# A change to a kernel

A Trainium2 kernel in raw Bass. Each change is traced through the code before it is run; then its result is given, and at the end why.

## The inputs

From the reference program:

~~~python
kernel_name = 'mk_sandwich_d1_jaxref_r4_ac2704'
_drawn_inputs = setup_inputs
def setup_inputs(seed: int=0):
    np.random.seed(seed)
    _w = jnp.asarray
    def _L0_attn_setup():
        import jax, jax.numpy as jnp
        import numpy as np
        DIM = 256
        HEADS = 16
        EPS = 1e-12
        key = jax.random.key(seed)
        ks = jax.random.split(key, 6)
        b, n, dim, h = (2, 512, DIM, HEADS)
        x = jax.random.normal(ks[0], (b, n, dim), dtype=jnp.float32)
        w_qkv = jax.random.normal(ks[1], (3 * dim, dim), dtype=jnp.float32) / np.sqrt(dim)
        w_out = jax.random.normal(ks[2], (dim, dim), dtype=jnp.float32) / np.sqrt(dim)
        b_out = jax.random.normal(ks[3], (dim,), dtype=jnp.float32) * 0.02
        norm_g = jnp.ones((1, h, 1, 1), dtype=jnp.float32)
        norm_b = jnp.zeros((1, h, 1, 1), dtype=jnp.float32)
        return {'x': x, 'w_qkv': w_qkv, 'w_out': w_out, 'b_out': b_out, 'norm_g': norm_g, 'norm_b': norm_b}
    _L0_attn_in = _L0_attn_setup()
    def _L0_ffn_setup():
        import jax, jax.numpy as jnp
        import numpy as np
        B, SEQ, DIM = (2, 1024, 256)
        E, S = (8, 128)
        HID = 4 * DIM
        SCALE = DIM ** 0.5
        def rmsnorm(x, gamma):
            n = jnp.linalg.norm(x, axis=-1, keepdims=True)
            return x / jnp.maximum(n, 1e-12) * SCALE * gamma
        key = jax.random.key(seed)
        ks = jax.random.split(key, 4)
        w_init = lambda k, shape: jax.random.normal(k, shape, dtype=jnp.float32) * 0.02
        return {'x': jax.random.normal(ks[0], (B, SEQ, DIM), dtype=jnp.float32), 'norm_gamma': jnp.ones((DIM,), jnp.float32), 'slot_norm_gamma': jnp.ones((DIM,), jnp.float32), 'slot_embeds': jax.random.normal(ks[1], (E, S, DIM), dtype=jnp.float32), 'w1': w_init(ks[2], (E, DIM, HID)), 'b1': jnp.zeros((E, HID), jnp.float32), 'w2': w_init(ks[3], (E, HID, DIM)), 'b2': jnp.zeros((E, DIM), jnp.float32)}
    _L0_ffn_in = _L0_ffn_setup()
    _d = {'L0_attn_x': _L0_attn_in['x'], 'L0_attn_w_qkv': _L0_attn_in['w_qkv'], 'L0_attn_w_out': _L0_attn_in['w_out'], 'L0_attn_b_out': _L0_attn_in['b_out'], 'L0_attn_norm_g': _L0_attn_in['norm_g'], 'L0_attn_norm_b': _L0_attn_in['norm_b'], 'L0_ffn_norm_gamma': _L0_ffn_in['norm_gamma'], 'L0_ffn_slot_norm_gamma': _L0_ffn_in['slot_norm_gamma'], 'L0_ffn_slot_embeds': _L0_ffn_in['slot_embeds'], 'L0_ffn_w1': _L0_ffn_in['w1'], 'L0_ffn_b1': _L0_ffn_in['b1'], 'L0_ffn_w2': _L0_ffn_in['w2'], 'L0_ffn_b2': _L0_ffn_in['b2']}
    _x0 = _d['L0_attn_x']
    _d['L0_attn_x'] = jax.random.normal(jax.random.fold_in(jax.random.key(seed), 1), (8, 512, 256), dtype=_x0.dtype)
    del _x0
    return _d
def setup_inputs(seed=0):
    import zlib
    import numpy as np
    out = dict(_drawn_inputs(seed))
    spreads = {'L0_attn_norm_g': (1.0, 0.2),
     'L0_attn_norm_b': (0.0, 0.1),
     'L0_ffn_norm_gamma': (1.0, 0.2),
     'L0_ffn_slot_norm_gamma': (1.0, 0.2),
     'L0_ffn_b1': (0.0, 0.1),
     'L0_ffn_b2': (0.0, 0.1)}
    factors = {'L0_attn_b_out': 4.533}
    for name, (base, spread) in spreads.items():
        noise = np.random.default_rng([zlib.crc32(name.encode()), seed]).standard_normal(out[name].shape)
        drawn = base * np.exp(spread * noise) if base else spread * noise
        out[name] = jnp.asarray(drawn.astype(out[name].dtype))
    for name, factor in factors.items():
        out[name] = (out[name] * factor).astype(out[name].dtype)
    return out
~~~

## The kernel

This version passes the check below. Parts that the changes do not touch are left out, as marked.

~~~python
from contextlib import ExitStack
import concourse.bass as bass
from concourse import mybir
from concourse.bass import ds
F32 = mybir.dt.float32
F32R = mybir.dt.float32r
ALU = mybir.AluOpType
ACT = mybir.ActivationFunctionType
AX = mybir.AxisListType
def attention_then_soft_moe(nc, x, wqkv_t, wout_t, bout, norm_g, norm_b, gamma, slot_gamma,
                            slots_in, w1, b1, w2, b2, identity, head_mask, head_pick, out):
    P = 128
    B, N, D = x.shape
    E, _, HID = w1.shape
    S = slots_in.shape[1]
    NT = N // P
    KD = D // P
    KH = HID // P
    HALVES = 2
    EH = E // HALVES
    BH = B // HALVES
    HALF = BH * S
    DZ = D + 2
    HPT = head_pick.shape[1]
    RING = 4
    XRING = 4
    LN_EPS = 1e-5
    NORM_EPS = 1e-12
    ROOT_D = float(D) ** 0.5
    PASSES = [(0, 0), (0, 1), (1, 0)]
    assert S == P and N == 512 and D == 256 and B == 8 and E == 8 and HALF == 512
    x2_dram = nc.dram_tensor("x2_scratch", [B, N, D], F32, kind="Internal").ap()
    comb_dram = nc.dram_tensor("combine_scratch", [B, E, P, N], F32, kind="Internal").ap()
    def token_tiles(ap):
        return ap.rearrange("b (t p) d -> p (b t) d", p=P)
# ... lines 36 to 39 left out
    with ExitStack() as ctx:
        def sem(name):
            return ctx.enter_context(nc.semaphore(name))
        def sb_in(scope):
            return lambda name, shape, dt=F32: scope.enter_context(nc.sbuf_tensor(name, shape, dt))
# ... lines 45 to 84 left out
            def of_stage(*dims):
                nonlocal at
                size = dims[0] * dims[1]
                at += size
                return stage[:, at - size:at].rearrange("p (a b) -> p a b", a=dims[0])
# ... lines 90 to 147 left out
            def of_parity(q):
                w1_r.append(sb(f"w1_r{q}", [P, 2, KD, HID], F32R))
                w2_r.append(sb(f"w2_r{q}", [P, 2, KH, D], F32R))
# ... lines 151 to 166 left out
        bank = [ctx.enter_context(nc.psum_tensor(f"bank{i}", [P, 512], F32)) for i in range(8)]
# ... lines 168 to 225 left out
        qT_in_psum = sem("qT_in_psum")
        qT_ready = sem("qT_ready")
        gq_in_psum = sem("gq_in_psum")
        qGq_ready = sem("qGq_ready")
        o_in_psum = sem("o_in_psum")
        norm_in_psum = sem("norm_in_psum")
        norm_clamped = sem("norm_clamped")
        norm_rooted = sem("norm_rooted")
        norm_inverted = sem("norm_inverted")
        o_scaled = sem("o_scaled")
        oT_in_psum = sem("oT_in_psum")
        oT_hi = sem("oT_hi")
        oT_split = sem("oT_split")
        proj_in_psum = sem("proj_in_psum")
        proj_ready = sem("proj_ready")
        p_squared = sem("p_squared")
        p_std = sem("p_std")
        p_rstd = sem("p_rstd")
        x2_ready = sem("x2_ready")
        x2_squared = sem("x2_squared")
        y_rooted = sem("y_rooted")
        y_step = sem("y_step")
        y_scaled = sem("y_scaled")
        y_ready = sem("y_ready")
        y_hi = sem("y_hi")
        y_split = sem("y_split")
        yT_in_psum = sem("yT_in_psum")
        yT_hi = sem("yT_hi")
        yT_ready = sem("yT_ready")
        logits_in_psum = sem("logits_in_psum")
        logits_kept = sem("logits_kept")
        disp_exp = sem("disp_exp")
        disp_inv = sem("disp_inv")
        disp_normed = sem("disp_normed")
        dispT_in_psum = sem("dispT_in_psum")
        disp_hi = sem("disp_hi")
        disp_split = sem("disp_split")
        slots_in_psum = sem("slots_in_psum")
        slots_ready = sem("slots_ready")
        run_min_step = sem("run_min_step")
        min_in_psum = sem("min_in_psum")
        tok_min_ready = sem("tok_min_ready")
        diag_ready = sem("diag_ready")
        shift_in_psum = sem("shift_in_psum")
        comb_shifted = sem("comb_shifted")
        comb_exp = sem("comb_exp")
        w_hi = [sem(f"w{n}_hi") for n in (1, 2)]
        w_split = [sem(f"w{n}_split") for n in (1, 2)]
        sl_hi = sem("sl_hi")
        sl_split = sem("sl_split")
        h_in_psum = sem("h_in_psum")
        h_act = sem("h_act")
        h_hi = sem("h_hi")
        h_split = sem("h_split")
        eo_steps = sem("eo_steps")
        eo_ready = sem("eo_ready")
        eo_padded = sem("eo_padded")
        eor_hi = sem("eor_hi")
        eor_split = [sem(f"eor_split{h}") for h in range(HALVES)]
        comb_hi = sem("comb_hi")
        comb_split = sem("comb_split")
        comb_used = sem("comb_used")
        pad_set = sem("pad_set")
        w2_summed = sem("w2_summed")
        w2_centred = sem("w2_centred")
        b2_summed = sem("b2_summed")
        b2_centred = sem("b2_centred")
        mix_squared = sem("mix_squared")
        mix_rooted = sem("mix_rooted")
        mix_inverted = sem("mix_inverted")
        out_ready = sem("out_ready")
        end_mixed = sem("end_mixed")
        end_squared = sem("end_squared")
        end_rooted = sem("end_rooted")
        end_inverted = sem("end_inverted")
        end_ready = sem("end_ready")
        end_stored = sem("end_stored")
        N_CONSTS = 7
        N_BIAS = 2
        N_WARM = 11
        PAIRS = B // 2
        ROUND_AT = [4, 6, 10, 12]
        REST_AT = [5, 7, 12, 14]
        SUM_AT, MEAN_AT, CENTRE_AT = (3, 4), 5, (6, 8)
        BEGUN = 3
        OUT_ROW_AT = [(B - 3, 3), (B - 3, 5), (B - 2, 1), (B - 2, 3), (B - 2, 5), (B - 1, 1), (B - 1, 3), (B - 1, 5)]
        def attention_finished(eng):
            eng.wait_ge(proj_ready, B)
            eng.wait_ge(snT_ready, KD * HALVES)
        def last_front_finished(eng):
            eng.wait_ge(heads_in_psum, B)
            eng.wait_ge(xn_split, B)
        def is_batch(b, n):
            return isinstance(b, int) and b == n
        def neg_logits(b, m):
            return neg_lt0[:, m // 2, m % 2, :] if is_batch(b, 0) else neg_lt[:, m, :]
        def dispatch(b, m):
            return disp0[:, m % RING // 2, m % 2, :] if is_batch(b, 0) else disp[:, m % RING, :]
        def dispatch_cols(b, m):
            return [(neg_max0 if is_batch(b, 0) else neg_max)[:, m:m + 1],
                    (z_disp0 if is_batch(b, 0) else z_disp)[:, m:m + 1],
                    (rz_disp0 if is_batch(b, 0) else rz_disp)[:, m:m + 1]]
        def weights_finished(eng):
            eng.wait_ge(slots_ready, B * HALVES * KD)
            eng.wait_ge(comb_exp, B * E)
            for r in range(RING):
                eng.wait_ge(comb_stored[r], 16 * B * E // RING)
        def experts_finished(eng):
            eng.wait_ge(eo_steps, E * HALVES * KH)
            eng.wait_ge(eo_ready, E * HALVES)
        def alone(eng):
            eng.nop(nofuse=True)
        def x_rows(b, t, n):
            return xin[:, ds((b % XRING) * NT + t, n), :]
        def weight_half(q, n, c):
            parts, raw = ((w1_r[q], w1_raw), (w2_r[q], w2_raw))[n]
            size = raw.shape[1] // 2
            rows = slice(c * size, (c + 1) * size)
            return raw[:, rows], parts[:, 0, rows], parts[:, 1, rows]
        def eo_rows(b):
            return slots_eo[:].rearrange("p (e f) n -> p e (f n)", f=HALVES)[:, :, ds(b * D, D)]
        def rest_of_eo(eng, b, u, h):
            eng.wait_ge(eor_hi, b * HALVES + h + 1)
            if not (isinstance(b, int) and b < 2):
                eng.wait_ge(comb_used, (b - 1) * E)
            alone(eng)
            es = slice(h * EH, (h + 1) * EH)
            eng.tensor_tensor(eo_r[u][:, 1, es, 0:D], eo_rows(b)[:, es], eo_r[u][:, 0, es, 0:D].bitcast(F32),
                              ALU.subtract).then_inc(eor_split[h], 1)
        def y_of(b):
            return y[:, ds(b % 2, 1)].rearrange("p a t d -> p (a t) d")
        block = ctx.enter_context(nc.Block())
        @block.sync
        def _(sp):
            def load_x(b):
                sp.dma_start(xin[:, ds((b % XRING) * NT, NT), :], x_v[:, ds(b * NT, NT), :]).then_inc(x_loaded, 16)
            for c in range(2):
                rows = slice(c * NT // 2, (c + 1) * NT // 2)
                sp.dma_start(xin[:, rows, :], x_v[:, rows, :]).then_inc(first_loaded[c], 16)
            sp.dma_start(ident[:], identity).then_inc(ident_loaded, 16)
            wqkv_v = wqkv_t.rearrange("(k p) o -> p k o", p=P)
            sp.dma_start(wqkvT[:, :, 0:D], wqkv_v[:, :, 0:D]).then_inc(wq_loaded, 16)
            sp.dma_start(wqkvT[:, :, D:3 * D], wqkv_v[:, :, D:3 * D]).then_inc(wkv_loaded, 16)
            for c in range(2):
                sp.wait_ge(first_loaded[c], 16)
            load_x(1)
            sp.dma_start(woutT[:], wout_t.rearrange("(k p) o -> p k o", p=P)).then_inc(wout_loaded, 16)
            sp.dma_start(mask[:], head_mask).then_inc(consts_loaded, 16)
            sp.dma_start(head_sel[:], head_pick).then_inc(consts_loaded, 16)
            sp.dma_start(g_col[:], norm_g).then_inc(consts_loaded, 16)
            sp.dma_start(b_col[:], norm_b).then_inc(consts_loaded, 16)
            sp.dma_start(bout_bc[:], bout.to_broadcast([P, D])).then_inc(consts_loaded, 16)
            sp.dma_start(gam[:], gamma).then_inc(consts_loaded, 16)
            sp.dma_start(sgam[:], slot_gamma).then_inc(consts_loaded, 16)
            sp.dma_start(se, slots_in.rearrange("e s d -> s e d")).then_inc(se_loaded, 16)
            def store_x2(b):
                sp.wait_ge(x2_ready, (b + 1) * NT)
                sp.dma_start(x2_v[:, ds(b * NT, NT), :], proj[:]).then_inc(x2_stored, 16)
            for b in (2, 3):
                sp.wait_ge(x_loaded, 16 * (b - 1))
                load_x(b)
            sp.dma_start(b1_sb[:], b1).then_inc(bias_loaded, 16)
            sp.dma_start(b2_bc[:], b2.to_broadcast([P, E, D])).then_inc(bias_loaded, 16)
            with sp.Fori(4, B) as b:
                sp.wait_ge(x_loaded, 16 * (b - 1))
                alone(sp)
                store_x2(b - 4)
                load_x(b)
            def load_x2(b):
                sp.dma_start(x2[:], x2_v[:, ds(b * NT, NT), :]).then_inc(x2_loaded, 16)
            sp.wait_ge(x2_stored, 16 * (B - 4))
            load_x2(0)
            for b in (B - 4, B - 3):
                store_x2(b)
            sp.wait_ge(y_ready, 1)
            load_x2(1)
            store_x2(B - 2)
            attention_finished(sp)
            sp.wait_ge(x2_stored, 16 * (B - 1))
            def load_weights(e):
                sp.dma_start(w1_raw, w1_v[:, ds(e * KD, KD), :]).then_inc(w_loaded, 16)
                sp.dma_start(w2_raw, w2_v[:, ds(e * KH, KH), :]).then_inc(w_loaded, 16)
            def store_combine(b, m):
                sp.wait_ge(comb_exp, b * E + m + 1)
                sp.dma_start(comb_v[:, ds(b * E + m, 1), :], comb[:, m % RING:m % RING + 1, :])\
                    .then_inc(comb_stored[m % RING], 16)
            def reload_and_store(b):
                sp.wait_ge(y_ready, b + 1)
                load_x2(b + 1)
                for m in range(E):
                    store_combine(b - 1, m)
            with sp.Fori(1, BH) as b:
                reload_and_store(b)
            store_x2(B - 1)
            reload_and_store(BH)
            sp.wait_ge(x2_squared, B * NT)
            sp.wait_ge(x2_stored, 16 * B)
            load_weights(0)
            with sp.Fori(BH + 1, B - 1) as b:
                reload_and_store(b)
            for b in (B - 2, B - 1):
                for m in range(E):
                    store_combine(b, m)
            weights_finished(sp)
            with sp.Fori(1, E) as e:
                for n in range(2):
                    sp.wait_ge(w_split[n], 2 * e)
                load_weights(e)
            for n in range(2):
                sp.wait_ge(w_split[n], 2 * E)
            def load_combine(b, u):
                sp.dma_start(comb_in[u], comb_v[:, ds(b * E, E), :]).then_inc(comb_loaded[u], 16)
            def load_residual(b, u):
                sp.dma_start(x2_d[:, u], x2_v[:, ds(b * NT, NT), :]).then_inc(x2d_loaded[u], 16)
            def store_out(b, u):
                sp.wait_ge(out_ready, b + 1)
                sp.dma_start(out_v[:, ds(b * NT, NT), :], mix[:, u]).then_inc(out_stored[u], 16)
            load_combine(0, 0)
            sp.wait_ge(h_in_psum, E * HALVES * KH)
            load_combine(1, 1)
            experts_finished(sp)
            for u in range(2):
                load_residual(u, u)
            def next_combine(b, u):
                sp.wait_ge(comb_split, (b + 1) * E)
                load_combine(b + 2, u)
            def store_and_reload(b, u):
                store_out(b, u)
                load_residual(b + 2, u)
            next_combine(0, 0)
            next_combine(1, 1)
            store_and_reload(0, 0)
            with sp.Fori(1, PAIRS - 1) as it:
                for u in range(2):
                    next_combine(2 * it + u, u)
                    store_and_reload(2 * it + u - 1, 1 - u)
            store_and_reload(B - 3, 1)
            store_out(B - 2, 0)
            for t in range(NT):
                sp.wait_ge(end_ready, t + 1)
                at = (B - 1) * NT + t
                sp.dma_start(out_v[:, at:at + 1, :], mix[:, 1, t:t + 1, :]).then_inc(end_stored, 16)
            for u in range(2):
                sp.wait_ge(out_stored[u], 16 * (PAIRS - u))
            sp.wait_ge(end_stored, 16 * NT)
            sp.wait_ge(x2_stored, 16 * B)
            for r in range(RING):
                sp.wait_ge(comb_stored[r], 16 * B * E // RING)
        @block.gpsimd
        def _(pool):
            for k in range(KD):
                pool.wait_ge(wout_summed, k + 1)
                nc.gpsimd.tensor_scalar(woutT[:, k, :], woutT[:, k, :], w_mean[:, k:k + 1], None, ALU.subtract)\
                    .then_inc(wout_centred, 1)
            pool.wait_ge(bout_summed, 1)
            nc.gpsimd.tensor_scalar(bout_bc[:], bout_bc[:], b_mean[:], None, ALU.subtract).then_inc(bout_centred, 1)
            pool.wait_ge(se_step, 4)
            for h in range(HALVES):
                for n in range(h * EH, (h + 1) * EH):
                    last = nc.gpsimd.tensor_scalar(se[:, n, :], se[:, n, :], se_scale[:, n:n + 1], 1.0,
                                                   ALU.mult, ALU.mult)
                last.then_inc(se_normed, 1)
            def normalise_dispatch(b, m):
                pool.wait_ge(disp_inv, b * E + m + 1)
                alone(pool)
                nc.gpsimd.tensor_scalar(dispatch(b, m), dispatch(b, m), dispatch_cols(b, m)[2], 1.0,
                                        ALU.mult, ALU.mult).then_inc(disp_normed, 1)
            def rest_of_y(b, k):
                pool.wait_ge(y_hi, b * KD + k + 1)
                alone(pool)
                cols = slice(k * P, (k + 1) * P)
                nc.gpsimd.tensor_tensor(y_r[:, 1, :, cols], y_of(b)[:, :, cols], y_r[:, 0, :, cols].bitcast(F32),
                                        ALU.subtract).then_inc(y_split, 1)
            def centre_out_rows(j):
                pool.wait_ge(w2_summed, j + 1)
                nc.gpsimd.tensor_scalar(w2_raw[:, j, :], w2_raw[:, j, :], w2_mean[:, j:j + 1], None, ALU.subtract)\
                    .then_inc(w2_centred, 1)
            def weights_of(b, centre=False):
                for m in range(E):
                    if m in (4, 6):
                        rest_of_y(b, m // 2 - 2)
                    normalise_dispatch(b, m)
                    if centre and (b, m) in OUT_ROW_AT:
                        centre_out_rows(OUT_ROW_AT.index((b, m)))
            weights_of(0)
            with pool.Fori(1, B - 3) as b:
# ... lines 512 to 515 left out
        def _(pe):
# ... lines 517 to 563 left out
            def value_sums(b):
                for h in range(KD):
                    for k in range(KD):
                        last = pe.matmul(bank[3][:, h:h + 1],
                                         wqkvT[:, k, 2 * D + h * P:2 * D + (h + 1) * P], xsum[:, k:k + 1],
                                         start=(k == 0), stop=(k == KD - 1))
                last.then_inc(sums_in_psum, 1)
# ... lines 571 to 604 left out
            def transpose_o(b):
                pe.wait_ge(o_scaled, b + 1)
                for h in range(KD):
                    for t in range(NT):
                        last = pe.transpose(bank[4 + h][:, t * P:(t + 1) * P], o_tok[:, t, h * P:(h + 1) * P], ident[:])
                    last.then_inc(oT_in_psum, 1)
# ... lines 611 to 794 left out
            def expert_out(e, q, i, first=False):
# ... lines 796 to 802 left out
                elif j == 0:
                    pe.wait_ge(eo_ready, (e - 1) * HALVES + f + 1)
                for c in range(BH):
                    for n, (a, w) in enumerate(PASSES):
                        last = pe.matmul(bank[4 + 2 * f + c // 2][:, (c % 2) * D:(c % 2 + 1) * D],
# ... lines 808 to 861 left out
        def _(sc):
# ... lines 863 to 870 left out
            def root_slots():
                sc.wait_ge(se_squared, E)
                act_fn(se_scale[:], se_sum[:], ACT.Sqrt, bias=zero_col[:]).then_inc(se_rooted, 1)
            def round_slots(h):
                for k in range(KD):
                    sc.wait_ge(seT_in_psum, h * KD + k + 1)
                    act_fn(snT[:, 0, k, h * EH * S:(h + 1) * EH * S], bank[4 + k][:, :], ACT.Copy,
                           scale=both_gam[:, k:k + 1]).then_inc(snT_hi, 1)
            def root_first():
                half = NT // 2
                sc.wait_ge(half_aggr, 1)
                act_fn(rstd[:, 0:half], mv[:, 0:half, 1], ACT.Sqrt, bias=eps_ln[:]).then_inc(half_std, 1)
                sc.wait_ge(x_aggr, 1)
                act_fn(rstd[:, half:NT], mv[:, half:NT, 1], ACT.Sqrt, bias=eps_ln[:]).then_inc(x_std, 1)
            def round_first():
                half = NT // 2
                sc.wait_ge(half_normed, 1)
                act_fn(xn_r[:, 0, 0:half], xn[:, 0:half], ACT.Copy).then_inc(half_hi, 1)
                sc.wait_ge(xn_ready, 1)
                act_fn(xn_r[:, 0, half:NT], xn[:, half:NT], ACT.Copy).then_inc(xn_hi, 1)
            def root_x(b):
                sc.wait_ge(x_aggr, b + 1)
                act_fn(rstd[:], mv[:, :, 1], ACT.Sqrt, bias=eps_ln[:]).then_inc(x_std, 1)
            def round_xn(b):
                sc.wait_ge(xn_ready, b + 1)
                sc.wait_ge(gram_in_psum, b)
                act_fn(xn_r[:, 0], xn[:], ACT.Copy).then_inc(xn_hi, 1)
# ... lines 898 to 905 left out
            def round_gram(b, first):
                sc.wait_ge(gram_in_psum, b + 1)
                if not first:
                    sc.wait_ge(gk_in_psum, b)
                act_fn(gram_r[:, 0], bank[2][:, :].rearrange("p (k d) -> p k d", k=KD), ACT.Copy)\
                    .then_inc(gram_hi, 1)
            def round_gk(b, first):
                if not first:
                    sc.wait_ge(heads_in_psum, b)
                sc.wait_ge(gk_in_psum, b + 1)
                act_fn(gk_r[:, 0], bank[0][:, :].rearrange("p (k d) -> p k d", k=KD), ACT.Copy).then_inc(gk_hi, 1)
            def keep_qT(b, h, first):
                if not first:
                    sc.wait_ge(o_in_psum, b)
                    sc.wait_ge(qGq_ready, b)
                sc.wait_ge(qT_in_psum, b * KD + h + 1)
                act_fn(qT[:, h, :], bank[h][:, :], ACT.Copy).then_inc(qT_ready, 1)
            def root_norm(b):
                sc.wait_ge(norm_clamped, b + 1)
                act_fn(nrm[:], nrm[:], ACT.Sqrt, bias=zero_col[:]).then_inc(norm_rooted, 1)
# ... lines 926 to 933 left out
            def square_proj(b, first=False, begin=0, end=NT):
                if begin == 0:
                    sc.wait_ge(proj_ready, b + 1)
                    if not first:
                        sc.wait_ge(x2_squared, b * NT)
                for t in range(begin, end):
                    if t:
                        sc.wait_ge(p_squared, b * NT + t)
                    act_fn(squares[:], proj[:, t, :], ACT.Square, bias=zero_col[:], accum_out=proj_sq[:, t:t + 1])\
                        .then_inc(p_squared, 1)
            def root_proj(b, first=False):
                sc.wait_ge(p_squared, (b + 1) * NT)
                if not first:
                    sc.wait_ge(x2_ready, b * NT)
                act_fn(rstd2[:], proj_sq[:], ACT.Sqrt, bias=eps_ln[:], scale=1.0 / D).then_inc(p_std, 1)
            def square_x2(b, begin, end):
                for t in range(begin, end):
                    sc.wait_ge(x2_ready, b * NT + t + 1)
                    if t:
                        sc.wait_ge(x2_squared, b * NT + t)
                    else:
                        sc.wait_ge(x_mean_kept, b + 1)
                        sc.wait_ge(p_squared, (b + 1) * NT)
                    alone(sc)
                    at = b * NT + t
                    act_fn(squares[:], proj[:, t, :], ACT.Square, scale=-1.0,
                           bias=mv_x[:, ds(at, 1), 0:1].rearrange("p a c -> p (a c)"),
                           accum_out=x2_sq[:, ds(at, 1)]).then_inc(x2_squared, 1)
            def mean_out_weights():
                sc.wait_ge(wout_loaded, 16)
                for k in range(KD):
                    act_fn(w_row[:, k, :], woutT[:, k, :], ACT.Copy, scale=1.0 / D, accum_out=w_mean[:, k:k + 1])\
                        .then_inc(wout_summed, 1)
            def mean_out_bias():
                sc.wait_ge(consts_loaded, 16 * N_CONSTS)
                act_fn(w_row[:, KD, :], bout_bc[:], ACT.Copy, scale=1.0 / D, accum_out=b_mean[:])\
                    .then_inc(bout_summed, 1)
            def attention(b, front=True, following=True, back=True, end=True, first_back=False, first_end=False,
# ... lines 972 to 990 left out
                if end and back:
                    square_x2(b - 2, 0, 2)
                if back:
                    root_norm(b - 1)
                if end and back:
                    square_x2(b - 2, 2, 3)
                if front:
                    keep_qT(b, 0, not back)
                if end and back:
                    square_x2(b - 2, 3, 4)
                if front:
                    keep_qT(b, 1, not back)
# ... lines 1003 to 1019 left out
            def round_yT(b, first=False, at=6):
                for k in range(KD):
                    sc.wait_ge(yT_in_psum, b * KD + k + 1)
                    if k == 0 and not first:
                        sc.wait_ge(logits_in_psum, b * E)
                    act_fn(yT_r[:, 0, k, :], bank[at + k][:, :], ACT.Copy).then_inc(yT_hi, 1)
            def root_x2(begin, end):
                sc.wait_ge(x2_squared, end * NT)
                cols = slice(begin * NT, end * NT)
                act_fn(roots[:, 0, cols], x2_sq[:, cols], ACT.Sqrt, bias=eps_ln[:], scale=1.0 / D)
                act_fn(roots[:, 1, cols], x2_sq[:, cols], ACT.Sqrt, bias=zero_col[:], scale=1.0 / D)\
                    .then_inc(y_rooted, 1)
            sc.wait_ge(consts_set, 1)
            act_fn(warm[:], zero_col[:], ACT.Sqrt, bias=zero_col[:])
            root_first()
            round_first()
            sc.wait_ge(wq_loaded, 16)
            act_fn(wqkv_r[:, 0, :, 0:D], wqkvT[:, :, 0:D], ACT.Copy).then_inc(wqkv_hi, 1)
            attention(0, back=False, end=False)
            attention(1, end=False, first_back=True)
            round_slots(0)
            attention(2, first_end=True)
            round_slots(1)
            with sc.Fori(3, B - 1) as b:
                attention(b)
            attention(B - 1, following=False, before_y=True)
            def round_y(b, k, first=False):
                if k == 0:
                    sc.wait_ge(y_ready, b + 1)
                if first:
                    last_front_finished(sc)
                else:
                    sc.wait_ge(slots_in_psum, (b * HALVES - 1) * KD + k + 1)
                cols = slice(k * P, (k + 1) * P)
                act_fn(y_r[:, 0, :, cols], y_of(b)[:, :, cols], ACT.Copy).then_inc(y_hi, 1)
            def exp_dispatch(b, m, first):
                sc.wait_ge(logits_kept, b * E + m + 1)
                if m >= RING or not first:
                    sc.wait_ge(dispT_in_psum, b * E + m - RING + 1)
                least, total, _ = dispatch_cols(b, m)
                act_fn(dispatch(b, m), neg_logits(b, m), ACT.Exp, bias=least, scale=-1.0,
                       accum_out=total).then_inc(disp_exp, 1)
            def round_dispatch(b, m, first):
                sc.wait_ge(dispT_in_psum, b * E + m + 1)
                h = m // EH
                if m % EH == 0 and not first:
                    sc.wait_ge(slots_in_psum, ((b - 1) * HALVES + h + 1) * KD)
                elif m == 0:
                    last_front_finished(sc)
                elif m == EH:
                    attention_finished(sc)
                act_fn(disp_r[h][:, 0, :, (m % EH) * S:(m % EH + 1) * S],
                       bank[2 + m % 2][:, :].rearrange("p (t s) -> p t s", t=NT), ACT.Copy).then_inc(disp_hi, 1)
            def keep_slots(b, h, k):
                sc.wait_ge(slots_in_psum, (b * HALVES + h) * KD + k + 1)
                alone(sc)
                dst = slots_eo[:, h * EH * HALVES:(h + 1) * EH * HALVES, :].rearrange("p (e f) n -> p e (f n)", f=HALVES)
                at = b * S + b // BH * (KD * HALF - BH * S) + k * HALF
                act_fn(dst[:, :, ds(at, S)], bank[4 + k][:, :].rearrange("p (e s) -> p e s", e=EH), ACT.Copy,
                       scale=gam[:, k:k + 1]).then_inc(slots_ready, 1)
            def exp_combine(b, m):
                sc.wait_ge(comb_shifted, b * E + m + 1)
                act_fn(comb[:, m % RING, :], comb[:, m % RING, :], ACT.Exp, bias=zero_col[:], scale=-1.0)\
                    .then_inc(comb_exp, 1)
            def sum_out_rows(j):
                if j == 0:
                    sc.wait_ge(w_loaded, 32)
                else:
                    sc.wait_ge(w2_summed, j)
                act_fn(w2_row[:], w2_raw[:, j, :], ACT.Copy, scale=1.0 / D, accum_out=w2_mean[:, j:j + 1])\
                    .then_inc(w2_summed, 1)
            def last_back_and_first_weights():
                b = B - 1
                square_proj(b - 1)
                root_proj(b - 1)
                square_x2(b - 1, 0, 3)
                root_norm(b)
                square_x2(b - 1, 3, 4)
                root_x2(B // 2, B - 1)
                exp_dispatch(0, 0, True)
                exp_dispatch(0, 1, True)
                round_oT(b, False)
                for m in range(2, E):
                    exp_dispatch(0, m, True)
                    if m >= 3:
                        round_dispatch(0, m - 3, True)
                    if m == 5:
                        round_y(0, 0, True)
                    if m == 6:
                        round_yT(1, first=True)
                        round_y(0, 1, True)
                round_dispatch(0, E - 3, True)
            def weights_of(b, second=False, last=False):
                for m in range(E):
                    if is_batch(b, 2) and m % 2:
                        square_proj(B - 1, begin=m // 2, end=m // 2 + 1)
                    if is_batch(b, 4) and m < NT:
                        square_x2(B - 1, m, m + 1)
                    if is_batch(b, b) and (b, m) in OUT_ROW_AT:
                        sum_out_rows(OUT_ROW_AT.index((b, m)))
                    if m % 2 == 0:
                        h, k = divmod(m // 2, KD)
                        keep_slots(b - 1, h, k)
                    if m in (4, 6):
                        round_y(b, m // 2 - 2)
                    if m == E - 1 and not last:
                        round_yT(b + 1)
                    if m < 2:
                        round_dispatch(b - 1, E - 2 + m, second)
                    if is_batch(b, 3) and m == 0:
                        root_proj(B - 1)
                    if is_batch(b, 5) and m == 0:
                        root_x2(B - 1, B)
                    exp_dispatch(b, m, False)
                    if m >= 2:
                        round_dispatch(b, m - 2, False)
                    exp_combine(b - 1, m)
            last_back_and_first_weights()
            weights_of(1, second=True)
            for b in range(2, B - 1):
                weights_of(b)
            weights_of(B - 1, last=True)
            def round_weights(e, q, n, c):
                sc.wait_ge(w_loaded, 32 * (e + 1))
                if n == 1:
                    sc.wait_ge(w2_centred, e * HALVES + KH + c - 1)
                raw, hi, lo = weight_half(q, n, c)
                act_fn(hi, raw, ACT.Copy).then_inc(w_hi[n], 1)
            sc.wait_ge(logits_in_psum, B * E)
            sc.wait_ge(y_split, B * KD)
            round_dispatch(B - 1, E - 2, False)
            keep_slots(B - 1, 0, 0)
            round_weights(0, 0, 0, 0)
            round_dispatch(B - 1, E - 1, False)
            round_weights(0, 0, 0, 1)
            exp_combine(B - 1, 0)
            keep_slots(B - 1, 0, 1)
            exp_combine(B - 1, 1)
            exp_combine(B - 1, 2)
            sc.wait_ge(slots_in_psum, (B - 1) * HALVES * KD + KD)
            round_weights(0, 0, 1, 0)
            exp_combine(B - 1, 3)
            round_weights(0, 0, 1, 1)
            keep_slots(B - 1, 1, 0)
            for m in range(4, E):
                exp_combine(B - 1, m)
            def activate(e, i, first):
                n = e * HALVES * KH + i
                sc.wait_ge(h_in_psum, n + 1)
                if i == 0 and first:
                    sc.wait_ge(bias_loaded, 16 * N_BIAS)
                if i >= 2 or not first:
                    sc.wait_ge(h_split, n - 1)
                alone(sc)
                act_fn(act[:, i % 2, :], bank[i % RING][:, :], ACT.Gelu, bias=b1_sb[:, ds(e * KH + i % KH, 1)])\
                    .then_inc(h_act, 1)
                sc.wait_ge(h_act, n + 1)
                if i >= RING or not first:
                    sc.wait_ge(eo_steps, n - RING + 1)
                act_fn(act_r[:, i % RING, 0, :], act[:, i % 2, :], ACT.Copy).then_inc(h_hi, 1)
            def round_combine(b, u, m, first=False):
                if m == 0:
                    sc.wait_ge(comb_loaded[u], 16 * (b // 2 + 1))
                if m >= RING or not first:
                    sc.wait_ge(comb_used, b * E + m - RING + 1)
                act_fn(comb_r[:, m % RING, 0, :], comb_in[u][:, m, :], ACT.Copy).then_inc(comb_hi, 1)
            def round_eo(b, u, h):
                if not (isinstance(b, int) and b < 2):
                    sc.wait_ge(comb_used, (b - 1) * E)
                alone(sc)
                es = slice(h * EH, (h + 1) * EH)
                act_fn(eo_r[u][:, 0, es, 0:D], eo_rows(b)[:, es], ACT.Copy).then_inc(eor_hi, 1)
            def expert(e, q, first=False, last=False):
                for i in range(HALVES * KH):
                    activate(e, i, first)
                    if first and i == 0:
                        keep_slots(B - 1, 1, 1)
                    if i == ROUND_AT[0] and not last:
                        if not first:
                            sc.wait_ge(eo_steps, e * HALVES * KH)
                        else:
                            weights_finished(sc)
                    if i in ROUND_AT and not last:
# ... lines 1203 to 1216 left out
            def square_mix(b, u, t):
                sc.wait_ge(comb_used, (b + 1) * E)
                act_fn(squared[:, t, :], bank[4 * u + t][:, 0:DZ], ACT.Square, bias=zero_col[:],
                       accum_out=mix_sq[:, u, t:t + 1]).then_inc(mix_squared, 1)
            def root_mix(b, u):
                sc.wait_ge(mix_squared, (b + 1) * NT)
                if not (isinstance(b, int) and b < 2):
                    sc.wait_ge(out_ready, b - 1)
                act_fn(rstd_d[:, u, :], mix_sq[:, u, :], ACT.Sqrt, bias=zero_col[:], scale=1.0 / D)                    .then_inc(mix_rooted, 1)
# ... lines 1226 to 1256 left out
        def _(dve):
# ... lines 1258 to 1284 left out
            def rest_of_wqkv(part):
                cols = slice(D, 3 * D) if part else slice(0, D)
                dve.wait_ge(wqkv_hi, part + 1)
                v.tensor_tensor(wqkv_r[:, 1, :, cols], wqkvT[:, :, cols], wqkv_r[:, 0, :, cols].bitcast(F32),
                                ALU.subtract).then_inc(wqkv_split, 1)
# ... lines 1290 to 1340 left out
            def invert_x_std(b):
                dve.wait_ge(x_std, b + 1)
                v.reciprocal(rstd[:], rstd[:]).then_inc(x_rstd, 1)
# ... lines 1344 to 1354 left out
            def rest_of_xn(b):
                dve.wait_ge(xn_hi, b + 1)
                v.tensor_tensor(xn_r[:, 1], xn[:], xn_r[:, 0].bitcast(F32), ALU.subtract).then_inc(xn_split, 1)
            def rest_of_xnT(b):
                for k in range(KD):
                    dve.wait_ge(xnT_hi, b * KD + k + 1)
                    last = v.tensor_tensor(xnT_r[:, 1, k, :], bank[k][:, :], xnT_r[:, 0, k, :].bitcast(F32),
                                           ALU.subtract)
                last.then_inc(xnT_split, 1)
            def rest_of_gram(b):
                dve.wait_ge(gram_hi, b + 1)
                v.tensor_tensor(gram_r[:, 1], bank[2][:, :].rearrange("p (k d) -> p k d", k=KD),
                                gram_r[:, 0].bitcast(F32), ALU.subtract).then_inc(gram_split, 1)
# ... lines 1368 to 1378 left out
            def rest_of_gk(b):
                dve.wait_ge(gk_hi, b + 1)
                v.tensor_tensor(gk_r[:, 1], bank[0][:, :].rearrange("p (k d) -> p k d", k=KD),
                                gk_r[:, 0].bitcast(F32), ALU.subtract).then_inc(gk_split, 1)
            def times_q(b):
                dve.wait_ge(gq_in_psum, b + 1)
                for h in range(KD):
                    last = v.tensor_tensor(qGq[:, h, :], bank[4 + h][:, :], qT[:, h, :], ALU.mult)
                last.then_inc(qGq_ready, 1)
            def clamp_norm(b):
                dve.wait_ge(norm_in_psum, b + 1)
                v.tensor_scalar(nrm[:], bank[3][:, 0:NT * KD * HPT], NORM_EPS * NORM_EPS, None, ALU.max)\
                    .then_inc(norm_clamped, 1)
# ... lines 1392 to 1412 left out
            def keep_proj(b, first):
# ... lines 1414 to 1423 left out
                last.then_inc(proj_ready, 1)
            def add_proj(b, begin=0, end=NT):
                if begin == 0:
                    dve.wait_ge(p_std, b + 1)
                    v.reciprocal(rstd2[:], rstd2[:]).then_inc(p_rstd, 1)
                    dve.wait_ge(p_rstd, b + 1)
                    alone(dve)
                for t in range(begin, end):
                    v.scalar_tensor_tensor(out=proj[:, t, :], in0=proj[:, t, :], scalar=rstd2[:, t:t + 1],
                                           in1=x_rows(b, t, 1).rearrange("p a d -> p (a d)"),
                                           op0=ALU.mult, op1=ALU.add).then_inc(x2_ready, 1)
            def rest_of_out_weights():
                dve.wait_ge(wout_hi, 1)
                v.tensor_tensor(wout_r[:, 1], woutT[:], wout_r[:, 0].bitcast(F32), ALU.subtract)\
                    .then_inc(wout_split, 1)
            def attention(b, front=True, following=True, back=True, end=True, first_back=False, first_end=False,
# ... lines 1440 to 1455 left out
                if end:
                    add_proj(b - 2)
                if back:
                    clamp_norm(b - 1)
# ... lines 1460 to 1485 left out
            def scale_y(n, begin, end):
                cols = slice(begin * NT, end * NT)
                inv_dev, length = sc_parts[:, 0, cols], sc_parts[:, 1, cols]
                dve.wait_ge(y_rooted, n + 1)
                v.reciprocal(inv_dev, roots[:, 0, cols]).then_inc(y_step, 1)
                dve.wait_ge(y_step, 4 * n + 1)
                v.scalar_tensor_tensor(out=length, in0=roots[:, 1, cols], scalar=ROOT_D, in1=inv_dev,
                                       op0=ALU.mult, op1=ALU.mult).then_inc(y_step, 1)
                dve.wait_ge(y_step, 4 * n + 2)
                v.tensor_scalar(length, length, NORM_EPS, 1.0 / ROOT_D, ALU.max, ALU.mult).then_inc(y_step, 1)
                dve.wait_ge(y_step, 4 * n + 3)
                v.reciprocal(length, length).then_inc(y_step, 1)
                dve.wait_ge(y_step, 4 * n + 4)
                v.tensor_tensor(sc_y[:, cols], length, inv_dev, ALU.mult).then_inc(y_scaled, 1)
# ... lines 1500 to 1509 left out
            def rest_of_yT(b, k, at=6):
                dve.wait_ge(yT_hi, b * KD + k + 1)
                v.tensor_tensor(yT_r[:, 1, k, :], bank[at + k][:, :], yT_r[:, 0, k, :].bitcast(F32),
                                ALU.subtract).then_inc(yT_ready, 1)
# ... lines 1514 to 1541 left out
                    before = run_min[:]
                v.tensor_tensor(run_min[:], before, neg_logits(b, m), ALU.min).then_inc(run_min_step, 1)
            def shift_combine(b, m, first=False):
                if m == 0:
                    dve.wait_ge(shift_in_psum, b + 1)
                if m >= RING or not first:
                    dve.wait_ge(comb_stored[m % RING], 16 * (b * (E // RING) + m // RING))
                v.tensor_tensor(comb[:, m % RING, :], neg_logits(b, m), bank[7][:, :], ALU.subtract)\
                    .then_inc(comb_shifted, 1)
            def invert_sum(b, m):
                dve.wait_ge(disp_exp, b * E + m + 1)
                _, total, inverse = dispatch_cols(b, m)
                v.reciprocal(inverse, total).then_inc(disp_inv, 1)
            def rest_of_dispatch(b, m):
                dve.wait_ge(disp_hi, b * E + m + 1)
                h, cols = m // EH, slice((m % EH) * S, (m % EH + 1) * S)
                v.tensor_tensor(disp_r[h][:, 1, :, cols], bank[2 + m % 2][:, :].rearrange("p (t s) -> p t s", t=NT),
                                disp_r[h][:, 0, :, cols].bitcast(F32), ALU.subtract).then_inc(disp_split, 1)
            def shift_of_tokens(b, first):
                dve.wait_ge(min_in_psum, b + 1)
                v.tensor_reduce(tok_min[:], bank[6][:, :].rearrange("p (t n) -> p t n", t=NT), AX.X, ALU.min)\
                    .then_inc(tok_min_ready, 1)
                dve.wait_ge(tok_min_ready, b + 1)
                if not first:
                    dve.wait_ge(shift_in_psum, b)
                for t in range(NT):
                    v.tensor_scalar(diag[:, t, :], ident[:], tok_min[:, t:t + 1], None, ALU.mult)\
                        .then_inc(diag_ready, 1)
            def last_back_and_first_weights():
                b = B - 1
                keep_proj(b - 1, False)
                times_q(b)
                keep_logits(0, 0, True)
                add_proj(b - 1)
                keep_logits(0, 1, True)
                clamp_norm(b)
                scale_o(b)
                keep_logits(0, 2, True)
                invert_sum(0, 0)
                keep_logits(0, 3, True)
                invert_sum(0, 1)
                rest_of_oT(b)
                keep_logits(0, 4, True)
                invert_sum(0, 2)
                fold_min(0, 1, True)
                rest_of_dispatch(0, 0)
                invert_sum(0, 3)
                keep_logits(0, 5, True)
                keep_proj(b, False)
                rest_of_dispatch(0, 1)
                invert_sum(0, 4)
                make_y(1, False)
                keep_logits(0, 6, True)
                rest_of_dispatch(0, 2)
                invert_sum(0, 5)
                keep_logits(0, 7, True)
                fold_min(0, 2, True)
                rest_of_dispatch(0, 3)
                for k in range(KD):
                    rest_of_yT(1, k)
                invert_sum(0, 6)
                fold_min(0, 3, True)
                rest_of_dispatch(0, 4)
                for m in (4, 5, 6):
                    fold_min(0, m, True)
                rest_of_dispatch(0, 5)
                fold_min(0, 7, True)
            def weights_of(b, second=False, last=False):
                invert_sum(b - 1, E - 1)
                shift_of_tokens(b - 1, second)
                rest_of_dispatch(b - 1, E - 2)
                shift_combine(b - 1, 0, second)
                for m in range(E):
                    keep_logits(b, m, False)
                    if m:
                        invert_sum(b, m - 1)
                    if m == 1:
                        rest_of_dispatch(b - 1, E - 1)
                    if m == E - 1 and not last:
                        for k in range(KD):
                            rest_of_yT(b + 1, k)
                    if m + 1 < E:
                        shift_combine(b - 1, m + 1, second)
                    if second and m == 3:
                        scale_y(1, B // 2, B - 1)
                    if is_batch(b, 3) and m >= NT:
                        add_proj(B - 1, m - NT, m - NT + 1)
                    if is_batch(b, 5) and m == 4:
                        scale_y(2, B - 1, B)
                    if m:
                        fold_min(b, m, False)
                    if m >= 2:
                        rest_of_dispatch(b, m - 2)
                    if m == 5 and not last:
                        make_y(b + 1)
            last_back_and_first_weights()
            attention_finished(dve)
            weights_of(1, second=True)
            dve.wait_ge(y_scaled, 2)
            for b in range(2, B - 2):
                weights_of(b)
            dve.wait_ge(y_scaled, 3)
            weights_of(B - 2)
            weights_of(B - 1, last=True)
            def rest_of_weights(e, q, n, c):
                raw, hi, lo = weight_half(q, n, c)
                dve.wait_ge(w_hi[n], 2 * e + c + 1)
                v.tensor_tensor(lo, raw, hi.bitcast(F32), ALU.subtract).then_inc(w_split[n], 1)
            def round_slots(e, f, first=False):
                if first:
                    dve.wait_ge(logits_in_psum, B * E)
                else:
                    dve.wait_ge(h_in_psum, e * HALVES * KH - (HALVES - 1 - f) * KH)
                v.tensor_copy(sl_r[f][:, 0], slots_of(e, f)).then_inc(sl_hi, 1)
            def rest_of_slots(e, f):
                dve.wait_ge(sl_hi, e * HALVES + f + 1)
                v.tensor_tensor(sl_r[f][:, 1], slots_of(e, f), sl_r[f][:, 0].bitcast(F32), ALU.subtract)\
                    .then_inc(sl_split, 1)
            def slots_of(e, f):
                return slots_eo[:, ds(e * HALVES + f, 1), :].rearrange("p a (k n) -> p (a k) n", k=KD)
            def split_slots(e, f, first=False):
                round_slots(e, f, first)
                rest_of_slots(e, f)
            invert_sum(B - 1, E - 1)
            shift_of_tokens(B - 1, False)
            rest_of_dispatch(B - 1, E - 2)
            rest_of_dispatch(B - 1, E - 1)
            shift_combine(B - 1, 0)
            shift_combine(B - 1, 1)
            dve.wait_ge(slots_ready, BH * HALVES * KD)
            round_slots(0, 0, first=True)
            shift_combine(B - 1, 2)
            rest_of_slots(0, 0)
            shift_combine(B - 1, 3)
            rest_of_weights(0, 0, 0, 0)
            shift_combine(B - 1, 4)
            rest_of_weights(0, 0, 0, 1)
            for m in range(5, E):
                shift_combine(B - 1, m)
            for c in range(2):
                rest_of_weights(0, 0, 1, c)
            def rest_of_act(e, i):
                n = e * HALVES * KH + i
                dve.wait_ge(h_hi, n + 1)
                v.tensor_tensor(act_r[:, i % RING, 1, :], act[:, i % 2, :], act_r[:, i % RING, 0, :].bitcast(F32),
                                ALU.subtract).then_inc(h_split, 1)
            def keep_eo(e, f):
                dve.wait_ge(eo_steps, (e * HALVES + f + 1) * KH)
                dve.wait_ge(b2_centred, 2)
                for c in range(BH // 2):
                    last = v.tensor_tensor(slots_eo[:, ds(e * HALVES + f, 1), c * 2 * D:(c + 1) * 2 * D]
                                           .rearrange("p a (c d) -> p (a c) d", d=D),
                                           bank[4 + 2 * f + c][:, :].rearrange("p (c d) -> p c d", d=D),
                                           b2_bc[:, ds(e, 1), :].to_broadcast([P, 2, D]), ALU.add)
                last.then_inc(eo_ready, 1)
            def pad_eo(u):
                dve.wait_ge(pad_set, 3)
                v.tensor_copy(eo_r[u][:, :, :, D:DZ], pad_r[:].unsqueeze(2).to_broadcast([P, 2, E, 2]))\
                    .then_inc(eo_padded, 1)
            def rest_of_combine(b, u, m):
                dve.wait_ge(comb_hi, b * E + m + 1)
                v.tensor_tensor(comb_r[:, m % RING, 1, :], comb_in[u][:, m, :], comb_r[:, m % RING, 0, :].bitcast(F32),
                                ALU.subtract).then_inc(comb_split, 1)
            def sum_rows(e, c):
                dve.wait_ge(w_loaded, 32 * (e + 1))
                cols = slice(c * KH // 2, (c + 1) * KH // 2)
                v.tensor_reduce(w2_mean[:, cols], w2_raw[:, cols, :], AX.X, ALU.add).then_inc(w2_summed, 1)
            def mean_of_rows(e):
                dve.wait_ge(w2_summed, 3 * e + KH - 1)
                v.tensor_scalar(w2_mean[:], w2_mean[:], 1.0 / D, None, ALU.mult).then_inc(w2_summed, 1)
            def centre_rows(e, c):
                dve.wait_ge(w2_summed, 3 * e + KH)
                cols = slice(c * KH // 2, (c + 1) * KH // 2)
                v.tensor_tensor(w2_raw[:, cols, :], w2_raw[:, cols, :], w2_mean[:, cols].unsqueeze(2)
                                .to_broadcast([P, KH // 2, D]), ALU.subtract).then_inc(w2_centred, 1)
# ... lines 1717 to 1810 left out
def kernel(L0_attn_x, L0_attn_w_qkv, L0_attn_w_out, L0_attn_b_out, L0_attn_norm_g, L0_attn_norm_b,
# ... lines 1812 to 1816 left out
    P = 128
    x = np.asarray(L0_attn_x)
    D = x.shape[2]
    heads = np.asarray(L0_attn_norm_g).size
    per_head = D // heads
    def by_row(a, rows):
        return np.ascontiguousarray(np.asarray(a).reshape(rows, P).T)
# ... lines 1824 to 1843 left out
    args = {k: nc.dram_tensor(f"in_{k}", a.shape, mybir.dt.from_np(a.dtype), kind="ExternalInput").ap()
            for k, a in arrays.items()}
    out = nc.dram_tensor("out_0", x.shape, F32, kind="ExternalOutput").ap()
# ... lines 1847 to 1850 left out
~~~

## The check

Each version is built for the chip and then run in the instruction-level simulator with its race detector on. The run must end, and the outputs must be finite and agree with the reference within bounds. A version can fail by a data race, a semaphore race, a deadlock, NaN or inf, wrong values, a read of memory that it has not written, or a refusal by the build. The simulator fills memory that was never written with NaN and refuses most reads of bytes that still belong to an earlier tile. The race detector takes semaphore waits and drains, with what follows from them, as order. Queue order serves between TensorE's matmuls and transposes, except in the row-tile case below; on another engine it does not order a compute instruction's write after an earlier compute instruction's read, whatever the distance. It also counts as data races, when nothing orders them, two engines on one PSUM bank and 32-partition quadrant, reads included; two matmuls from different row tiles of one tiling mode into one bank and quadrant; and two Pool instructions in which different Q7 cores both read or both write the same 16 partitions, the cores being counted from each operand's start partition. A wait on an engine's compute instruction covers its earlier compute instructions. Most reads of SBUF or PSUM bytes last written under another tensor's name are refused, padding included.

## Change 1, to the kernel above

~~~diff
--- before.py
+++ after.py
@@ -1113,8 +1113,8 @@
                 for m in range(E):
                     if is_batch(b, 2) and m % 2:
                         square_proj(B - 1, begin=m // 2, end=m // 2 + 1)
-                    if is_batch(b, 4) and m < NT:
-                        square_x2(B - 1, m, m + 1)
+                    if is_batch(b, 4) and m in (0, 2, 4, 6):
+                        square_x2(B - 1, m // 2, m // 2 + 1)
                     if is_batch(b, b) and (b, m) in OUT_ROW_AT:
                         sum_out_rows(OUT_ROW_AT.index((b, m)))
                     if m % 2 == 0:
@@ -1624,8 +1624,10 @@
                         shift_combine(b - 1, m + 1, second)
                     if second and m == 3:
                         scale_y(1, B // 2, B - 1)
-                    if is_batch(b, 3) and m >= NT:
-                        add_proj(B - 1, m - NT, m - NT + 1)
+                    if is_batch(b, 3) and m in (2, 6):
+                        add_proj(B - 1, m // 4, m // 4 + 1)
+                    if is_batch(b, 4) and m in (1, 3):
+                        add_proj(B - 1, m // 2 + 2, m // 2 + 3)
                     if is_batch(b, 5) and m == 4:
                         scale_y(2, B - 1, B)
                     if m:
~~~

### Trace

1. The diff, hunk by hunk.
 - ScalarE `weights_of`, b=4: `square_x2(B - 1, t, t + 1)` moves from m=0,1,2,3 to m=0,2,4,6, with t=m//2. It touches `proj`, `squares`, `x2_sq`, `x2_ready` and `x2_squared`.
 - VectorE `weights_of`: `add_proj(B - 1, ...)` moves from b=3, m=4..7 to four places. They are b=3, m=2 (t=0); b=3, m=6 (t=1); b=4, m=1 (t=2); b=4, m=3 (t=3). It touches `proj`, `rstd2`, `xin`, `p_std`, `p_rstd` and `x2_ready`.

2. Index coverage. On VectorE, 2//4=0, 6//4=1, 1//2+2=2 and 3//2+2=3, so tiles 0,1,2,3 come once each and in order. `begin == 0` is true only for the first, so the reciprocal still runs once. On ScalarE, 0,2,4,6 give t=0,1,2,3. Every tile is covered.

3. Is `rstd2` ready at the earlier place, b=3, m=2? `add_proj` waits on `p_std` for 8. ScalarE issues `root_proj(B - 1)` at b=3, m=0, before `exp_dispatch(3, 0)`. VectorE at m=2 first runs `invert_sum(3, 1)`, which waits for `disp_exp` of 3*8+2=26, an increment that ScalarE makes after `root_proj`. The new wait therefore asks for nothing later than what that queue position already required.

4. ScalarE's squares. t=0 waits `x2_ready` for 29, made at VectorE b=3, m=2. t=1 at m=2 waits for 30, made at b=3, m=6. t=2 at m=4 waits for 31 and t=3 at m=6 waits for 32, from VectorE b=4, m=1 and m=3. The writes to `squares` are chained through `x2_squared`. `root_x2(B - 1, B)` at b=5, m=0 waits for 32, and ScalarE has issued all four squares by then. No order is lost here.

5. Who else waits on `x2_ready`? SP runs `with sp.Fori(1, BH)`, then `store_x2(B - 1)`, then `reload_and_store(BH)`. `store_x2(7)` opens with `sp.wait_ge(x2_ready, (b + 1) * NT)`, that is 32. Before the change, 32 was reached at VectorE b=3, m=7. Now it is reached at b=4, m=3. Does VectorE need anything from SP between those two points?

6. What SP has stored before that wait. `reload_and_store(b)` stores the combine tiles of batch b-1. The loop b=1,2,3 stores batches 0, 1 and 2. Ring slot 0 takes m=0 and m=4 of each batch, so `comb_stored[0]` stands at 16*6=96. Batch 3 is stored only by `reload_and_store(4)`, after `store_x2(7)`.

7. What VectorE asks for in `weights_of(4)`. `shift_combine(3, m)` waits `comb_stored[m % RING]` for `16 * (b * (E // RING) + m // RING)`.
 - Before the loop, m=0: 16*(6+0)=96 on slot 0, met by batch 2.
 - Trips 0, 1, 2 run `shift_combine(3, 1)`, `(3, 2)` and `(3, 3)`: 96 on slots 1, 2, 3, met by batch 2's m=5,6,7.
 - Trip 1 also runs `add_proj` for t=2, so `x2_ready` becomes 31.
 - Trip 3 runs `shift_combine(3, 4)`: 16*(6+1)=112 on slot 0. This needs the seventh store, that of (3, 0).

8. Order inside trip 3. The line `shift_combine(b - 1, m + 1, second)` stands above the new `if is_batch(b, 4) and m in (1, 3)`. VectorE meets the wait for 112 first, and `add_proj` for t=3 is behind it in the same stream. SP waits for `x2_ready` of 32 while holding 31, and the store of (3, 0) is behind that. The cycle is closed: VectorE waits for SP's store, and SP waits for VectorE's last `add_proj`.

9. Could another increment break the cycle? In the printed code, `comb_stored` is raised only by `store_combine` on SP. `x2_ready` is raised only in `add_proj`: seven earlier batches give 28, plus three tiles makes 31. The calls with `B - 1` are the four moved ones. Parts of `keep_logits`, `make_y` and `fold_min` are left out, but nothing in them could reorder SP's printed sequence. The `second` flag is False for b=4, and m=4 >= RING makes the wait unconditional anyway.

10. Would some fault appear earlier? The moved tiles of `proj` keep their chain of `p_squared`, `p_std`, `x2_ready` and `x2_squared`. No later x load reuses the `xin` slot of batch 7, and `load_weights(0)` still waits on `x2_squared` and `x2_stored`. No race shows ahead of the stop.

11. Weighing. The cycle of step 8 does not depend on timing: every schedule reaches `comb_stored[0]` at 96 with `x2_ready` at 31. The forecast is a hang in batch 4's weights, with ScalarE and the others stalling behind it.

Verdict before the run: it deadlocks (chance of passing: 2 in 100).

### Result

The version deadlocked.

~~~text
DeadlockException: Deadlock detected!
simulate(): machine quiescent with 7 timeline(s) still parked — deadlock:
  Core 0: SP waits for DVE, DVE waits for SP.
  The program has branches, so an instruction said to be still to come may never run.
  Core 0: SP is stuck at I-218 (DMACopy, kernel.py:383): x2_ready (Sem183) is 31 and must be >= 32. DVE I-7979 (TensorScalarPtr, kernel.py:1432) would add 1, but comes 1 instruction after I-7978, where DVE is stuck.
  Core 0: DVE is stuck at I-7978 (TensorTensor, kernel.py:1549): comb_stored0 (Sem112) is 96 and must be >= 112. SP I-222 (DMACopy, kernel.py:410) would add 16, but comes 2 instructions after I-218, where SP is stuck; 7 more instructions would add to it.
  Core 0: PL is stuck at I-561 (EventSemaphore, just before kernel.py:491): disp_inv (Sem197) is 35 and must be >= 36. DVE I-7991 (Reciprocal, kernel.py:1554) would add 1, but comes 8 instructions after I-7978, where DVE is stuck; 28 more instructions would add to it.
  Core 0: PE is stuck at I-1964 (EventSemaphore, just before kernel.py:691): disp_normed (Sem198) is 35 and must be >= 36. PL I-547 (TensorScalarPtr, kernel.py:491) adds 1 on each pass of its loop, and PL is stuck in that loop at I-561; 31 more instructions would add to it.
  Core 0: ACT is stuck at I-5593 (EventSemaphore, just before kernel.py:1060): logits_kept (Sem195) is 36 and must be >= 37. DVE I-7989 (TensorScalarPtr, kernel.py:1531) would add 1, but comes 7 instructions after I-7978, where DVE is stuck; 27 more instructions would add to it.
~~~

## Trying a fix

Steps 5 to 8 found it: SP I-218 is `store_x2(7)` at `x2_ready` 31; DVE I-7978 is `shift_combine(3, 4)` at `comb_stored0` 96. Batch 3's combine stores must precede that wait, so `reload_and_store(BH)` goes first, still ahead of the `x2_stored` wait before `load_weights(0)`.

~~~diff
--- before.py
+++ after.py
@@ -417,6 +417,6 @@
             with sp.Fori(1, BH) as b:
                 reload_and_store(b)
+            reload_and_store(BH)
             store_x2(B - 1)
-            reload_and_store(BH)
             sp.wait_ge(x2_squared, B * NT)
             sp.wait_ge(x2_stored, 16 * B)
~~~

SP now stores (3, 0) once `comb_exp` is 25, so `comb_stored[0]` reaches 112 without the last `add_proj`. After batch 3's stores, `x2_ready` 32 needs nothing more from SP. The later store still precedes the `x2_stored` wait of 128, which guards `load_weights(0)` and the reload of batch 7. The risk left is a reuse of `proj` or `xin` in the left-out lines that the later reads now meet; this seems small. Chance of passing: 91 in 100.

The patched version passed the check.

The pass confirms that the swap ends the cycle and that no later reuse of `proj` or `xin` fails the check; the patched version was not run on a chip. It cures the fault and keeps both moves. It gives up storing batch 7's `x2` ahead of batch 3's combine tiles. "Batch 3's combine stores must precede that wait" is too strong: only the store of (3, 0) must come before SP's wait for 32, and only while the last `add_proj` stays below `shift_combine(3, 4)`. Moving `add_proj` above `shift_combine` in VectorE's trip, not run, would break the cycle too.

## Why change 1 failed

The rule comes from the code: two in-order streams each hold, behind a wait, the increment that the other needs, so no timing frees them. Before the change the last `add_proj` stood in batch 3, where `shift_combine(2, m)` asks for at most 80, met by batch 2's stores ahead of `store_x2(B - 1)`. A chip would hang too: the Trainium skill's "Debugging Trainium Hangs" names unsatisfiable waits as a cause.

The trace in hindsight. The forecast was right. Steps 7 and 8 decided it, and steps 6 and 9 hold in their counts. Step 9 rested partly on left-out parts of `keep_logits`, `make_y` and `fold_min`; the message settles that doubt, as it names SP and DVE waiting for each other at these two semaphores. The failing run stopped without a race report, in line with step 10, and the patched version, which runs past that point, passed the check.

To carry over. When a producer's increments are moved later in one engine's stream, find each wait on another engine for a count that needs one of them. Check whether anything queued behind that wait is needed by the producer, directly or through another engine, before it reaches its new place, here the ring stores behind `store_x2(B - 1)`.
